# Two-layer graph network with relation-typed and edge-attribute messages summed by target

A Trainium2 kernel in Tile, and a series of changes to it. Each change is traced through the code, then its result is given.

The first layer gathers source rows with `P_`, multiplies them on `T_` with one-hot relation and window matrices, and adds the products into two alternating `tables`; the second layer does the like with edge attributes and an MLP. `InOrder` puts every instruction issued through `V_`, `S_`, `T_`, `Q_` or `P_` behind the one before it on that engine, so the order in which Python generators are stepped becomes the order on the engine. In each inner step of `first_layer` the generators `open_step`, `fresh` and `coming` advance: `fresh` starts the table of a later node block through `some`, and `coming` prepares the next part of the edges through `codes`. Both use a tile of tag `hT` with one slot, because `pa`, `hT`, `pT` and `pab` take 4 + 1 + 1 + 2 slots of `own_ps1`, all eight banks that the Trainium skill's page "PSUM — Partial Sum Buffer" gives a partition. The list `bank` is a build-time lock: whoever finds it filled yields in `take(bank)` until the holder clears it.

## The inputs

The reference program's inputs, by name, type and shape:

~~~text
x: float32 [12500, 64]
src: int32 [212500]
dst: int32 [212500]
edge_attr_8: float32 [212500, 8]
edge_type_16: int32 [212500]
L0_gnn_weight: float32 [16, 64, 64]
L1_gnn_W1: float32 [136, 64]
L1_gnn_b1: float32 [64]
L1_gnn_W2: float32 [64, 64]
L1_gnn_b2: float32 [64]
~~~

## The kernel

This version passes the check below. Parts that the changes do not touch are left out, as marked.

~~~python
from contextlib import ExitStack, contextmanager
import numpy as np
import concourse.bacc as bacc
import concourse.bass as bass
import concourse.tile as tile
from concourse import mybir
from concourse._compat import with_exitstack
from concourse.bass_utils import run_bass_kernel_spmd
from concourse.masks import make_identity, make_upper_triangular
F32 = mybir.dt.float32
BF16 = mybir.dt.bfloat16
I32 = mybir.dt.int32
AF = mybir.ActivationFunctionType
ALU = mybir.AluOpType
AX = mybir.AxisListType
ENG = mybir.EngineType
PSUM = bass.MemoryType.PSUM
DRAM = bass.MemoryType.DRAM
P = 128
N = 12500
D = 64
R = 16
EA = 8
E = 212500
EPS = 1e-5
NB = -(-N // P)
LB = 14
assert NB % LB == 0
FRONT = (6, 14, 14, 14, 14, 14, 12, 6, 4)
assert sum(FRONT) == NB
NT = 1664
EP = NT * P
PAD_DST = N
DA = D + 1
G = 4
W = 40
WT = 12
RW = R * WT
RH = R // 2
HW = RH * WT
AHEAD = 128
AHEAD2 = AHEAD + 28
NGR = NT // G
NTR = -(-E // P)
NTC = -(-(E - N) // P)
NGC = -(-NTC // G)
ROW = 208
WIN = 224
CL = 202
PARTS = EP // (P * ROW)
UPTO = [0, 188, 384, 580, 776, 972, 1168, 1364, 2 * -(-NTC // 2)]
PMAX = max(b - a for a, b in zip(UPTO, UPTO[1:]))
EC = EP - N + P * 8 // 5 + 7
LROW = 416
LWIN = 672
LN = 32
LPARTS = EP // (P * LROW)
LOOPS_UPTO = [0, 2560, 5632, 8704, NB * P]
SRC = 1 << 14
MOVE = 1 << 19
L1_PE, L1_ADD = (2, 1), (5, 2)
L2_Z, L2_HID, L2_PE, L2_ADD = (3, 1), (4, 1), (6, 1), (9, 1)
def turns(lag, n):
    most, least = lag
    of = {}
    for g in range(n):
        of.setdefault(g + max(least, min(most, most - (g - (n - 40)) // 4)), []).append(g)
    return of
NW = NB * P + W
BS = 2
GS2 = 17
SLACK = 2
SN = BS * P
NFIN = NB // BS + 1
BLOCKS = [(BS * k, BS) for k in range(NFIN - 2)] + [(NB - 2, 1), (NB - 1, 1)]
NREG = NFIN - 3
FIN = [-(-GS2 * (k + 1) // 2) + SLACK - 1 for k in range(NREG)] + [408, 412, NGR - 1]
STEP = [sum(f < g for f in FIN) for g in range(NGR)]
# ... lines 79 to 98 left out
LEAST, MOST = bounds()
W3 = 3 * W
A9 = 9 * EA
ACH = 512
RG = 8
RB = 4
NCH = 8
NG = NT // P
SB = 8
NS = -(-((EP + NB * (P - 1)) // P) // SB) * SB
NSB = NS // SB
CH = 17
assert NSB % CH == 0
JT = -(-NS // P)
REC = 4 + EA
def bc(ap, axis, n, shape):
    return ap.unsqueeze(axis).to_broadcast(shape)
# ... lines 116 to 118 left out
):
    nc = tc.nc
    V, S, G_, T = nc.vector, nc.scalar, nc.gpsimd, nc.tensor
    keep = ctx.enter_context(tc.tile_pool(name="keep", bufs=1))
    dram = ctx.enter_context(tc.tile_pool(name="dram", bufs=1, space=DRAM))
    h_rows = dram.tile([NB * P, D], F32, name="h_rows")
    a_rows = dram.tile([NB * P, D], F32, name="a_rows")
    b_rows = dram.tile([NW, 3 * D], BF16, name="b_rows")
    attr_p = dram.tile([3, EA, EP], BF16, name="attr_p")
    dst_l = dram.tile([NGR, G * P], BF16, name="dst_l")
    edges_c = dram.tile([EC * 2, 1], I32, name="edges_c")
    t_loop = dram.tile([NB * P, 1], F32, name="t_loop")
    ident = keep.tile([P, P], F32, name="ident")
    make_identity(nc, ident)
    iota_n = keep.tile([P, P], F32, name="iota_n")
    G_.iota(iota_n, pattern=[[1, P]], base=0, channel_multiplier=0, allow_small_or_imprecise_dtypes=True)
    eps = keep.tile([P, 1], F32, name="eps")
    V.memset(eps, EPS)
    x_sb = keep.tile([P, NB * D], F32, name="x_sb")
    x3 = x_sb.rearrange("p (b d) -> p b d", d=D)
    tail = N - (NB - 1) * P
    def load_x():
        V.memset(x3[:, NB - 1, :], 0.0)
        for k, nb in enumerate(FRONT):
            b0 = sum(FRONT[:k])
            full = min(b0 + nb, NB - 1)
            nc.sync.dma_start(x3[:, b0:full, :], x[b0 * P : full * P].rearrange("(b p) d -> p b d", p=P))
        nc.sync.dma_start(x3[:tail, NB - 1, :], x[(NB - 1) * P :])
    flag = keep.tile([1, 1], I32, name="flag")
    NCK = 3 * PARTS + 4 * LPARTS + 3
    odds = keep.tile([P, NCK], F32, name="odds")
    V.memset(odds, 0.0)
    odds_of = iter([odds[:, k : k + 1] for k in range(NCK)])
    iota_s = keep.tile([P, RW], F32, name="iota_s")
    G_.iota(iota_s, pattern=[[1, RW]], base=0, channel_multiplier=0, allow_small_or_imprecise_dtypes=True)
    neg_w = keep.tile([W3, 1], F32, name="neg_w")
    G_.iota(neg_w, pattern=[[0, 1]], base=0, channel_multiplier=-1, allow_small_or_imprecise_dtypes=True)
    for k in (2, 1):
        part_k = keep.tile([W3, 1], F32, name=f"part{k}")
# ... lines 158 to 162 left out
    def stats(pool, b0, nb, name, V=V):
        st = pool.tile([P, nb, 6], F32, name=f"{name}_st")
        mv = pool.tile([P, nb, 2], F32, name=f"{name}_mv")
        rs = pool.tile([P, 2, nb], F32, name=f"{name}_rs")
# ... lines 167 to 173 left out
    def layer_norm(pool, b0, nb, name):
        shape = [P, nb, D]
        mv, rs = stats(pool, b0, nb, name)
        h = pool.tile(shape, F32, name=f"{name}_h")
        V.tensor_tensor(h, x3[:, b0 : b0 + nb, :], bc(mv[:, :, 0], 2, D, shape), op=ALU.subtract)
        V.scalar_tensor_tensor(h, h, 0.0, bc(rs, 2, D, shape), op0=ALU.max, op1=ALU.mult)
        return h
    def front(wk):
        def rows_of_sources(b0, nb):
            mv, rs = stats(wk, b0, nb, "r")
            off = wk.tile([P, nb], F32, name="r_off")
            V.scalar_tensor_tensor(off, mv[:, :, 0], -1.0, rs, op0=ALU.mult, op1=ALU.mult)
            h = wk.tile([P, nb, D], F32, name="r_h", bufs=4)
# ... lines 187 to 189 left out
            if on_s < nb:
# ... lines 191 to 193 left out
                V.scalar_tensor_tensor(h[:, v, :], h[:, v, :], 0.0, bc(rs[:, v], 2, D, shape), op0=ALU.max, op1=ALU.mult)
            nc.sync.dma_start(h_rows[b0 * P : (b0 + nb) * P, :].rearrange("(b p) c -> p b c", p=P), h)
        for k, nb in enumerate(FRONT):
            yield rows_of_sources(sum(FRONT[:k]), nb)
    def in_order():
        with ExitStack() as c2:
            own = c2.enter_context(tc.tile_pool(name="own", bufs=1))
            land = c2.enter_context(tc.tile_pool(name="land", bufs=14))
            c3 = c2.enter_context(ExitStack())
            prep = c3.enter_context(tc.tile_pool(name="prep", bufs=2))
            last_ins = {}
            @contextmanager
            def behind(engine):
                with ExitStack() as st:
                    if engine in last_ins:
                        st.enter_context(tc.issue_after(last_ins[engine].ins))
                    yield
            class InOrder:
                def __init__(self, engine):
                    self.engine = engine
                def __getattr__(self, name):
                    def issue(*args, **kw):
                        with behind(self.engine):
                            last_ins[self.engine] = getattr(self.engine, name)(*args, **kw)
                        return last_ins[self.engine]
                    return issue
            V_, S_, T_, Q_, P_ = (InOrder(e) for e in (V, S, T, nc.sync, G_))
            def load_rows(c, Q):
                w = prep.tile([P, 3, WIN + 1], I32, name="c_in")
                Q.dma_start(w, rows_c[c])
                return w, first_of(rows_c[c], Q)
            def first_of(rows, Q):
                d = prep.tile([P // 2, 2], I32, name="r_first")
                Q.dma_start(d, rows[:, 0, :1].rearrange("(h p) o -> p (h o)", h=2))
                return d
            rows_0 = load_rows(0, nc.sync)
            load_x()
            tables = [own.tile([P, RH, SN + AHEAD], F32, name=f"table{k}") for k in range(2)]
            src_c = own.tile([P, UPTO[-1]], I32, name="src_c")
            rsel = own.tile([P, RH], F32, name="rsel")
            G_.iota(rsel, pattern=[[2, RH]], base=0, channel_multiplier=0, allow_small_or_imprecise_dtypes=True)
            V.tensor_single_scalar(rsel[D:], rsel[D:], 1.0, op=ALU.add)
            place_c = own.tile([P // 2, PARTS, 2], F32, name="place_c")
# ... lines 237 to 243 left out
            none = own.tile([1, NB * P - N], F32, name="none")
            V.memset(none, -1.0)
            nc.scalar.dma_start(t_loop[N:, :].rearrange("n o -> o n"), none)
            wrel = own.tile([P, RH, D], F32, name="wrel")
            for k in range(2):
                nc.scalar.dma_start(wrel[k * D : (k + 1) * D], w_rel[k::2].rearrange("r i o -> i r o"))
            local = own.tile([P, NT], F32, name="local")
            sums = [own.tile([DA, SN + AHEAD2], F32, name=f"sums{k}") for k in range(2)]
            first_row = own.tile([1, NGR], I32, name="first_row")
            nc.scalar.dma_start(first_row, first.unsqueeze(0))
            src_i = own.tile([P, NT], I32, name="src_i")
            nc.scalar.dma_start(src_i, src_t)
            place_row = own.tile([1, NGR], I32, name="place_row")
            nc.scalar.dma_start(place_row, step_t[::G].unsqueeze(0))
            w1ab = own.tile([P, 2, D], F32, name="w1ab")
            for k in range(2):
                nc.scalar.dma_start(w1ab[k * D : (k + 1) * D], w1[: 2 * D].rearrange("(k i) o -> i k o", k=2))
            b1_bc = own.tile([P, D], F32, name="b1_bc")
            nc.scalar.dma_start(b1_bc, b1.unsqueeze(0).to_broadcast([P, D]))
            w2b = own.tile([DA, D], F32, name="w2b")
            nc.scalar.dma_start(w2b[:D, :], w2)
            nc.scalar.dma_start(w2b[D:DA, :], b2.unsqueeze(0))
            w1c = own.tile([EA, D], F32, name="w1c")
            w1c_p = own.tile([EA, 3, D], BF16, name="w1c_p")
            w1c_9 = own.tile([A9, D], BF16, name="w1c_9")
# ... lines 269 to 276 left out
            NHID = 6
            hid = [own.tile([P, G, DA], F32, name=f"hid{k}") for k in range(NHID)]
            for t in hid:
                V.memset(t[:, :, D:], 1.0)
            zero = own.tile([W, 3 * D], BF16, name="zero")
            V.memset(zero, 0.0)
            nc.scalar.dma_start(b_rows[NB * P :, :], zero)
            def rest(n):
                for _ in range(n):
                    yield
            def local_targets():
                n = NGR // RB
                d = prep.tile([n, RB, G * P], I32, name="local_d", bufs=1)
                f = prep.tile([n, RB], I32, name="local_f", bufs=1)
                o = prep.tile([n, RB, G * P], BF16, name="local_o", bufs=1)
# ... lines 292 to 305 left out
            def locals_of(c):
                n = NT // NCH
                cs = slice(c * n, (c + 1) * n)
                d = prep.tile([P, n], I32, name="local_e", bufs=1)
                f = prep.tile([P, n // G], I32, name="local_w", bufs=1)
# ... lines 311 to 320 left out
            def attributes(c):
                k = P // EA
                cols = lambda t: t.rearrange("i (k e) -> i k e", k=k)[:, :, c * ACH : (c + 1) * ACH]
                a = wk.tile([P, ACH], F32, name="attr_a")
                rest = wk.tile([P, ACH], F32, name="attr_r")
                parts = wk.tile([P, 3, ACH], BF16, name="attr_p")
# ... lines 327 to 339 left out
            def compact(c, rows, V, rest):
                d0 = prep.tile([P, 1], F32, name="c_d0")
                few = prep.tile([P, 1], F32, name="c_few")
                rows, firsts = rows
                at = prep.tile([P // 2, 2], F32, name="c_at")
                to = prep.tile([P // 2, 2], I32, name="c_to")
                f = prep.tile([P, 3, WIN + 1], F32, name="c_f", bufs=1)
                v = prep.tile([P, WIN], I32, name="c_v", bufs=1)
                move = prep.tile([P, WIN], I32, name="c_move", bufs=1)
                w = prep.tile([P, CL, 2], I32, name="c_out")
                dst_w, src_w, typ_w = rows[:, 0, :], rows[:, 1, :WIN], rows[:, 2, :WIN]
                past, m, word = f[:, 0, :], f[:, 1, :WIN], f[:, 2, :WIN]
                V.tensor_copy(d0, dst_w[:, :1])
                V.tensor_scalar(past, dst_w, d0, None, op0=ALU.subtract)
                yield
                V.tensor_tensor(m, past[:, 1:], past[:, :WIN], op=ALU.is_equal)
                V.tensor_tensor(m, m, past[:, :WIN], op=ALU.mult)
                yield
                V.tensor_scalar(word, typ_w, 1.0, 0.0, op0=ALU.add, op1=ALU.max)
                V.tensor_scalar(word, word, float(R + 1), float(SRC), op0=ALU.min, op1=ALU.mult)
                yield
                V.tensor_tensor(word, word, src_w, op=ALU.add)
                V.scalar_tensor_tensor(v, m, float(MOVE), word, op0=ALU.mult, op1=ALU.add)
                yield
                V.tensor_single_scalar(next(odds_of), past[:, WIN - 1 : WIN], float(WIN - 1 - CL), op=ALU.is_gt)
                V.tensor_single_scalar(few, past[:, ROW : ROW + 1], float(ROW - CL), op=ALU.is_lt)
                V.scalar_tensor_tensor(
                    next(odds_of), dst_w[:, ROW : ROW + 1], float(N), few, op0=ALU.is_lt, op1=ALU.mult
                )
                V.tensor_tensor(at, place_c[:, c, :], firsts, op=ALU.subtract)
                V.tensor_scalar(at, at, 0.0, float(EC - CL), op0=ALU.max, op1=ALU.min)
                V.tensor_single_scalar(to, at, 2.0, op=ALU.mult)
                yield
                for k in range(5):
                    n = 1 << k
                    V.tensor_single_scalar(move, v, MOVE << k, op=ALU.bitwise_and)
                    V.copy_predicated(v[:, : WIN - n], move[:, n:], v[:, n:])
                    yield
                V.tensor_single_scalar(w[:, :, 0], v[:, :CL], MOVE - 1, op=ALU.bitwise_and)
                V.tensor_single_scalar(move[:, :CL], v[:, :CL], 19, op=ALU.logical_shift_right)
                yield
                V.tensor_scalar(w[:, :, 1], move[:, :CL], d0, None, op0=ALU.add)
                yield from rest(8)
                yield from store(edges_c, to, w.rearrange("p c k -> p (c k)"), rest)
            def store(table, to, rows, rest):
                for half in range(2):
                    P_.indirect_dma_start(
                        out=table[:, :],
                        out_offset=bass.IndirectOffsetOnAxis(ap=to[:, half : half + 1], axis=0),
                        in_=rows[half * P // 2 : (half + 1) * P // 2],
                        in_offset=None,
                    )
                    yield from rest(16)
            def load_loops(q):
                w = prep.tile([P, 3, LWIN + 1], I32, name="l_in", bufs=1)
                Q_.dma_start(w, rows_l[q])
                return w, first_of(rows_l[q], Q_)
            def loops(q, rows):
                d0 = prep.tile([P, 1], F32, name="l_d0")
                few = prep.tile([P, 1], F32, name="l_few")
                rows, firsts = rows
                to = prep.tile([P // 2, 2], I32, name="l_to")
                f = prep.tile([P, 4, LWIN + 1], F32, name="l_f", bufs=1)
                top = prep.tile([P, LN], F32, name="l_top")
                top_i = prep.tile([P, LN], I32, name="l_top_i")
                dst_w, src_w, typ_w = rows[:, 0, :], rows[:, 1, :LWIN], rows[:, 2, :LWIN]
                past, ends, key, typ = f[:, 0, :], f[:, 1, :LWIN], f[:, 2, :LWIN], f[:, 3, :LWIN]
                V_.tensor_copy(d0, dst_w[:, :1])
                V_.tensor_scalar(past, dst_w, d0, None, op0=ALU.subtract)
                yield
                V_.tensor_tensor(ends, past[:, 1:], past[:, :LWIN], op=ALU.subtract)
                yield
                V_.tensor_scalar(typ, typ_w, 1.0, 0.0, op0=ALU.add, op1=ALU.max)
                yield
                V_.tensor_scalar(key, past[:, :LWIN], -32.0, 32.0 * 64, op0=ALU.mult, op1=ALU.add)
                yield
                V_.scalar_tensor_tensor(key, typ, float(R + 1), key, op0=ALU.min, op1=ALU.add)
                yield
                V_.scalar_tensor_tensor(key, ends, 1.0, key, op0=ALU.is_equal, op1=ALU.mult)
                yield
                own_w = slice(0, LROW)
                V_.scalar_tensor_tensor(
                    typ[:, own_w], ends[:, own_w], -1.0, ends[:, own_w], op0=ALU.add, op1=ALU.mult, accum_out=next(odds_of)
                )
                yield
                V_.tensor_tensor(typ[:, own_w], src_w[:, own_w], dst_w[:, own_w], op=ALU.not_equal)
                yield
                V_.scalar_tensor_tensor(
                    typ[:, own_w], typ[:, own_w], 1.0, ends[:, own_w], op0=ALU.mult, op1=ALU.mult, accum_out=next(odds_of)
                )
                V_.tensor_single_scalar(next(odds_of), past[:, LROW : LROW + 1], float(LN), op=ALU.is_gt)
                V_.tensor_single_scalar(few, past[:, LWIN:], float(LN), op=ALU.is_lt)
                V_.scalar_tensor_tensor(next(odds_of), dst_w[:, LWIN:], float(N), few, op0=ALU.is_lt, op1=ALU.mult)
                V_.tensor_scalar(to, firsts, 0.0, float(NB * P - LN), op0=ALU.max, op1=ALU.min)
                yield
                for k in range(0, LN, 8):
                    V_.max(out=top[:, k : k + 8], in_=key)
                    yield
                    if k + 8 < LN:
                        V_.match_replace(out=key, in_to_replace=top[:, k : k + 8], in_values=key, imm_value=0.0)
                        yield
                V_.tensor_copy(top_i, top)
                V_.tensor_single_scalar(top_i, top_i, 31, op=ALU.bitwise_and)
                V_.tensor_scalar(top, top_i, -1.0, None, op0=ALU.add)
                yield from rest(8)
                yield from store(t_loop, to, top, rest)
                stored.append(q)
                yield
            stored = []
            def load_tiles(c, Q):
                b0, b1 = UPTO[c], UPTO[c + 1]
                n = b1 - b0
                q = prep.tile([PMAX // 2, 2, P, 2], I32, name="t_in")
                row = prep.tile([1, 2, PMAX], I32, name="t_row")
# ... lines 454 to 458 left out
            def codes(c, q, row, psA, V, S, T, rest):
                b0, nt = UPTO[c], UPTO[c + 1] - UPTO[c]
                n = nt // 2
                i_ = prep.tile([PMAX // 2, 3, 2, P], I32, name="t_i", bufs=1)
                f = prep.tile([PMAX // 2, 3, 2, P], F32, name="t_f", bufs=1)
                most = prep.tile([PMAX // 2, 1], F32, name="t_most")
                code = prep.tile([P, PMAX], F32, name="code")
                places = prep.tile([1, PMAX], I32, name="places")
# ... lines 467 to 477 left out
                V.tensor_tensor(most[:n], d[:, 0, P - 1 :], d[:, 1, P - 1 :], op=ALU.max)
                V.tensor_single_scalar(next(odds_of)[:n], most[:n], float(WT), op=ALU.is_ge)
                yield
                V.scalar_tensor_tensor(d, rel, float(WT // 2), d, op0=ALU.mult, op1=ALU.add)
# ... lines 482 to 494 left out
                yield from take(bank)
                turned = psA.tile([P, 2, 2, PMAX // 2], F32, name="hT", bufs=1)
# ... lines 497 to 503 left out
                bank.clear()
                yield
            bank = []
            def take(bank):
                while bank:
                    yield
                bank.append(1)
            def gather(table, idx, g, last):
                t = land.tile([P, G, D], F32, name="rows")
                tiles = [i for i in range(G) if g * G + i < last]
                for i in tiles:
                    k = g * G + i
                    P_.indirect_dma_start(
                        out=t[:, i, :],
                        out_offset=None,
                        in_=table,
                        in_offset=bass.IndirectOffsetOnAxis(ap=idx[:, k : k + 1], axis=0),
                    )
                return t, len(tiles)
            def relations(code, k, n):
                off = wk.tile([P, G, RW], BF16, name="off_r")
                oh = wk.tile([P, G, RW], F32, name="oh_r", bufs=L1_PE[0] + 2)
                for i in range(n):
                    S_.activation(off[:, i, :], iota_s, AF.Abs, bias=code[:, k + i : k + i + 1])
                S_.activation(oh[:, :n, :], off[:, :n, :], AF.Relu, bias=1.0, scale=-1.0)
                return oh
            def windows(row, k, top, engine, n=RG):
                with behind(engine.engine):
# ... lines 532 to 537 left out
                    )
                return vals
            def go_on(k):
                n = BLOCKS[k][1] * P
                S_.copy(tables[(k + 1) % 2][:, :, :AHEAD], tables[k % 2][:, :, n : n + AHEAD])
            def finish(k, psA):
# ... lines 544 to 548 left out
                pT = psA.tile([P, BS, D], F32, name="pT", bufs=1)
# ... lines 550 to 563 left out
                st = wk.tile([P, nb, 6], F32, name="s_st")
                mv = wk.tile([P, nb, 2], F32, name="s_mv")
                rs = wk.tile([P, 2, nb], F32, name="s_rs")
                h = wk.tile([P, nb, D], F32, name="s_h")
# ... lines 568 to 578 left out
                hT_p = psA.tile([P, P], F32, name="pab", bufs=2)
# ... lines 580 to 582 left out
                hT = wk.tile([P, P], F32, name="hT")
                S_.copy(hT[:rows, :], hT_p[:rows, :])
                yield from rest(2)
                ab = wk.tile([P, 2, BS, D], F32, name="ab")
                bp = wk.tile([P, BS, 3, D], BF16, name="bp")
                pabs = []
                for i in range(nb):
                    pab = psA.tile([P, 2, D], F32, name="pab", bufs=2)
# ... lines 591 to 602 left out
                rows = slice(b0 * P, (b0 + nb) * P)
                Q_.dma_start(a_rows[rows, :].rearrange("(b p) d -> p b d", p=P), ab[:, 0, :nb, :])
                yield
                b_f, bp = ab[:, 1, :nb, :], bp[:, :nb]
# ... lines 607 to 611 left out
                yield
                Q_.dma_start(
                    b_rows[rows, :].rearrange("(b p) c -> p b c", p=P), bp.rearrange("p b k d -> p b (k d)")
                )
            codes_of = {}
            def begin(k, psA):
                b0 = BLOCKS[k][0] + (1 if k else 0)
                n = min(b0 + 2, NB) - b0
                yield from some(tables[k % 2], AHEAD if k else 0, b0, n, psA)
            def some(t, at, b0, n, psA):
                if n <= 0:
                    return
                assert (b0 + n) * P <= LOOPS_UPTO[len(stored)]
                rows = slice(b0 * P, (b0 + n) * P)
                h = prep.tile([P, BS, D], F32, name="b_h")
                rel = prep.tile([P, BS * P], F32, name="b_rel")
                Q_.dma_start(h[:, :n], h_rows[rows, :].rearrange("(b p) d -> p b d", p=P))
                Q_.dma_start(rel[:, : n * P], t_loop[rows, :].rearrange("n o -> o n").to_broadcast([P, n * P]))
                yield from rest(12)
                yield from take(bank)
                turned = psA.tile([P, BS * P], F32, name="hT", bufs=1)
# ... lines 633 to 642 left out
                for r in range(RH):
# ... lines 644 to 651 left out
                    if r + 1 == RH:
                        bank.clear()
                    yield
            def verdict(psA):
                span = prep.tile([NGR // G, 2, G], I32, name="v_span", bufs=1)
                bad = prep.tile([NGR // G, G], F32, name="v_bad", bufs=1)
                lim = prep.tile([1, 2, 2, max(len(LEAST), len(MOST))], I32, name="v_lim", bufs=1)
                bad_l = prep.tile([1, max(len(LEAST), len(MOST))], F32, name="v_bad_l", bufs=1)
                count = prep.tile([P, 1], F32, name="v_count", bufs=1)
                one = prep.tile([P, 1], F32, name="v_one", bufs=1)
                Q_.dma_start(span[:, 0, :], first.rearrange("(n g) -> n g", g=G))
                Q_.dma_start(span[:, 1, :], last.rearrange("(n g) -> n g", g=G))
                Q_.dma_start(lim[:, 0, :, : len(LEAST)], least.unsqueeze(0))
                Q_.dma_start(lim[:, 1, :, : len(MOST)], most.unsqueeze(0))
                V_.memset(one, 1.0)
                yield from rest(8)
                V_.scalar_tensor_tensor(
                    bad, span[:, 1, :], -float(W), span[:, 0, :], op0=ALU.add, op1=ALU.is_ge,
                    accum_out=next(odds_of)[: NGR // G],
                )
                for k, (n, op) in enumerate(((len(LEAST), ALU.is_lt), (len(MOST), ALU.is_gt))):
                    V_.scalar_tensor_tensor(
                        bad_l[:, :n], lim[:, k, 0, :n], 0.0, lim[:, k, 1, :n], op0=ALU.add, op1=op,
                        accum_out=next(odds_of)[:1],
                    )
                assert not list(odds_of)
                V_.tensor_single_scalar(odds, odds, 0.0, op=ALU.not_equal)
                V_.tensor_reduce(count, odds, axis=AX.X, op=ALU.add)
                yield from rest(4)
                all_p = psA.tile([1, 1], F32, name="pab", bufs=2)
                T_.matmul(all_p, lhsT=one, rhs=count, start=True, stop=True)
                yield from rest(4)
                V_.tensor_copy(flag, all_p)
                yield
            def chain(*parts):
                for part in parts:
                    yield from part
            def prepare(c, psA):
                rows = load_rows(c, Q_)
                yield from rest(6)
                yield from compact(c, rows, V_, rest)
                yield from rest(16)
                q, row = load_tiles(c, Q_)
                yield from rest(10)
                yield from codes(c, q, row, psA, V_, S_, T_, rest)
            def more_loops(q):
                rows = load_loops(q)
                yield from rest(8)
                yield from loops(q, rows)
            def beside_part(c, psA):
                if c + 1 < PARTS:
                    yield from prepare(c + 1, psA)
                if c % 2 == 0 and c < 6:
                    yield from more_loops(c // 2 + 1)
                if c == 1:
                    yield from local_targets()
                yield from locals_of(c)
                if c + 1 == PARTS:
                    yield from verdict(psA)
            def first_layer(psA, loops_0):
                for _ in loops(0, loops_0):
                    pass
                for _ in chain(begin(0, psA), some(tables[0], SN, BS, 1, psA), begin(1, psA)):
                    pass
                open_step, beside, coming, fresh = iter(()), iter(()), iter(()), iter(())
                n_of, oh_of, rows_of, pa_of = {}, {}, {}, {}
                of_pe, of_add = turns(L1_PE, NGC), turns(L1_ADD, NGC)
                chunk = 0
                def part_of(g):
                    c = sum(g * G >= b for b in UPTO[1:])
                    return c, g * G - UPTO[c]
                def products(g, i):
                    for half in range(2):
                        T_.matmul(
                            pa_of[g][half * D : (half + 1) * D, i, :],
                            lhsT=rows_of[g][:, i, :],
                            rhs=oh_of[g][:, i, half * HW : (half + 1) * HW],
                            start=True,
                            stop=True,
                        )
                def add(a, i):
                    k = a * G + i
                    if i < n_of[a]:
# ... lines 735 to 739 left out
                        to = tables[STEP1[a] % 2][:, :, bass.ds(at.pop(k), WT)]
                        V_.tensor_tensor(to, to, pa_of[a][:, i, :].rearrange("p (r n) -> p r n", r=RH), op=ALU.add)
                at = {}
                for it in range(NGC + L1_ADD[1]):
                    g = it
                    if g < NGC:
                        c, kc = part_of(g)
                        if kc == 0:
                            for _ in coming:
                                next(fresh, None)
                            coming = beside_part(c, psA)
                        if g % 12 == 6 and chunk < EP // (P // EA) // ACH:
                            for _ in beside:
                                pass
                            beside = attributes(chunk)
                            chunk += 1
# ... lines 756 to 758 left out
                    for g in now:
                        pa_of[g] = psA.tile([P, G, HW], F32, name="pa", bufs=4)
                    for j in range(max(len(now), len(adds))):
                        for i in range(G):
# ... lines 763 to 768 left out
                            for _ in range(1 if a <= FIN1[NREG - 1] else 2 if a <= FIN1[NFIN - 2] else 3):
                                next(open_step, None)
                            next(fresh, None)
                            next(coming, None)
                            if i % 2:
                                next(beside, None)
                        if j < len(adds) and adds[j] in FIN1:
                            k = FIN1.index(adds[j])
                            for _ in open_step:
                                pass
                            for _ in fresh:
                                next(coming, None)
# ... lines 781 to 783 left out
                            if k + 2 < NFIN:
                                fresh = chain(rest(14), begin(k + 2, psA))
                for _ in coming:
                    pass
                for _ in beside:
                    pass
                for _ in open_step:
                    pass
            def results(k, ps):
                (b0, nb), t = BLOCKS[k], sums[k % 2]
                po = ps.tile([P, BS, D], F32, name="po", bufs=1)
# ... lines 795 to 798 left out
                o = wk2.tile([P, BS, D], F32, name="o", bufs=3)
# ... lines 800 to 811 left out
            def second_layer(ps):
                iota_p = ps.tile([P, W], F32, name="iota_p", bufs=1)
# ... lines 814 to 818 left out
                for it in range(NGR + L2_ADD[1]):
                    g = it
                    if g < NGR:
                        if g % RG == 0:
                            at_b.update(enumerate(windows(first_row, g, PAD_DST, Q_), g))
                        if g % RB == 0:
                            local_bc = wk2.tile([W3, RB * G * P], BF16, name="local_bc", bufs=3)
# ... lines 826 to 831 left out
                        if n:
                            bw = wk2.tile([W3, D], BF16, name="bw", bufs=10)
# ... lines 834 to 836 left out
                            at9 = wk2.tile([A9, G * P], BF16, name="at9", bufs=10)
# ... lines 838 to 844 left out
                            off = wk2.tile([W3, G * P], BF16, name="off")
                            ohT = wk2.tile([W3, G * P], BF16, name="ohT", bufs=6)
# ... lines 847 to 850 left out
                            if g % 2 == 0:
                                pz = ps.tile([P, 2, G, D], F32, name="pz", bufs=4)
# ... lines 853 to 857 left out
                    for g in of_z.get(it, []):
                        n = n_of[g]
                        if n:
                            hid_of[g] = wk2.tile([P, G, D], F32, name="z", bufs=3)
                            V_.tensor_tensor(hid_of[g][:, :n, :], pz_of.pop(g)[:, :n, :], a_of.pop(g)[:, :n, :], op=ALU.add)
                    for g in of_hid.get(it, []):
                        n = n_of[g]
                        if n:
# ... lines 866 to 868 left out
                            oh_of[g] = wk2.tile([P, G, W], F32, name="oh", bufs=5)
# ... lines 870 to 875 left out
                    for g in of_pe.get(it, []):
                        n = n_of[g]
                        if n:
                            if g % 4 == 0:
                                pa = ps.tile([DA, 4, W], F32, name="pa", bufs=2)
# ... lines 881 to 901 left out
            with tc.tile_pool(name="own_ps1", bufs=1, space=PSUM) as psA:
                with tc.tile_pool(name="front", bufs=2) as fr:
# ... lines 904 to 916 left out
                wk = c3.enter_context(tc.tile_pool(name="first_wk", bufs=2))
                first_layer(psA, loops_0)
            c3.close()
            wk2 = c2.enter_context(tc.tile_pool(name="second_wk", bufs=2))
            last_ins.clear()
            with tc.tile_pool(name="own_ps2", bufs=1, space=PSUM) as psB:
                second_layer(psB)
    def in_any_order():
        load_x()
        with ExitStack() as c0:
            rel_rows = dram.tile([NB * P, R * D], F32, name="rel_rows")
            rel_table = rel_rows.rearrange("n (r d) -> (n r) d", r=R)
            recs = dram.tile([P * NS, REC], I32, name="recs")
            blk_dram = dram.tile([2, P * JT], I32, name="blk_dram")
            recs_by_part = recs.rearrange("(p j) w -> p (j w)", p=P)
            early = c0.enter_context(tc.tile_pool(name="early", bufs=1))
            blk_row = early.tile([1, 2, P * JT], I32, name="blk_row")
            with ExitStack() as c1:
                big = c1.enter_context(tc.tile_pool(name="p1big", bufs=1))
                wk = c1.enter_context(tc.tile_pool(name="p1wk", bufs=2))
                ps1 = c1.enter_context(tc.tile_pool(name="p1ps1", bufs=1, space=PSUM))
                ps2 = c1.enter_context(tc.tile_pool(name="p1ps2", bufs=2, space=PSUM))
                upper = big.tile([P, P], BF16, name="upper")
                make_upper_triangular(nc, upper, val=1.0, diag=False)
                ones = big.tile([P, P], BF16, name="ones")
                V.memset(ones, 1.0)
                pick = big.tile([P, 2 * P - 1], BF16, name="pick")
                V.memset(pick, 0.0)
                V.memset(pick[:, P - 1 : P], 1.0)
                iota_b = big.tile([P, NB], BF16, name="iota_b")
                G_.iota(iota_b, pattern=[[1, NB]], base=0, channel_multiplier=0, allow_small_or_imprecise_dtypes=True)
                wrel = big.tile([D, R, D], F32, name="wrel")
                nc.scalar.dma_start(wrel, w_rel.rearrange("r i o -> i r o"))
                dst_i = big.tile([P, NT], I32, name="dst_i")
                src_i = big.tile([P, NT], I32, name="src_i")
                typ_i = big.tile([P, NT], I32, name="typ_i")
# ... lines 953 to 955 left out
                tmp_i = big.tile([P, NT], I32, name="tmp_i")
                hi = big.tile([P, NT], BF16, name="hi")
                lo = big.tile([P, NT], F32, name="lo")
# ... lines 959 to 962 left out
                ok = big.tile([P, NT], F32, name="ok")
                typ_f = big.tile([P, NT], F32, name="typ_f")
                row_f = big.tile([P, NT], F32, name="row_f")
# ... lines 966 to 972 left out
                fill = big.tile([P, NS // SB, REC], I32, name="fill")
# ... lines 974 to 978 left out
                OB = 16
                def one_hot(t0):
                    oh = wk.tile([P, OB, NB], BF16, name="oh", bufs=3)
                    V.tensor_tensor(
                        oh,
                        bc(hi[:, t0 : t0 + OB], 2, NB, [P, OB, NB]),
                        bc(iota_b, 1, OB, [P, OB, NB]),
                        op=ALU.is_equal,
                    )
                    return oh
                cnt = big.tile([P, NG, NB], BF16, name="cnt")
                for g in range(NG):
                    pc = ps1.tile([P, NB], F32, name="pc")
# ... lines 992 to 996 left out
                pt = ps1.tile([P, NB], F32, name="pc")
                for g in range(NG):
                    T.matmul(pt, lhsT=ones, rhs=cnt[:, g, :], start=(g == 0), stop=(g == NG - 1))
                tot = big.tile([P, 4, NB], F32, name="tot")
                tot_i = big.tile([P, NB], I32, name="tot_i")
# ... lines 1002 to 1009 left out
                jt = big.tile([P, JT], F32, name="jt")
                G_.iota(jt, pattern=[[1, JT]], base=0, channel_multiplier=JT, allow_small_or_imprecise_dtypes=True)
                ends = big.tile([P, JT, NB], F32, name="ends")
                V.tensor_tensor(ends, bc(jt, 2, NB, [P, JT, NB]), bc(tot[:, 2, :], 1, JT, [P, JT, NB]), op=ALU.is_ge)
                blk = big.tile([P, JT], F32, name="blk")
                V.tensor_reduce(blk, ends, axis=AX.X, op=ALU.add)
                blk_i = big.tile([P, 2, JT], I32, name="blk_i")
# ... lines 1017 to 1020 left out
                offs = big.tile([P, NG, NB], F32, name="offs")
                for g in range(NG):
                    po = ps1.tile([P, NB], F32, name="pc")
# ... lines 1024 to 1027 left out
                LB = 14
                hs = {}
                def relation_products(b):
# ... lines 1031 to 1033 left out
                    hT_p = ps1.tile([D, P], F32, name="hT_p")
                    T.transpose(hT_p, h[:, b % LB, :], ident)
                    hT = wk.tile([D, P], F32, name="hT")
                    S.copy(hT, hT_p)
                    pr = ps1.tile([P, R * D], F32, name="pr")
# ... lines 1039 to 1047 left out
                    rows = wk.tile([P, R * D], F32, name="rows", bufs=3)
# ... lines 1049 to 1051 left out
                CB = 13
                n_batches = NT // OB
                for q in range(n_batches):
                    t0 = q * OB
                    if q % CB == 0:
                        cs = slice(t0, t0 + CB * OB)
                        at = wk.tile([P, CB * OB, EA], F32, name="at")
                        nc.scalar.dma_start(at, attr.rearrange("(p j) w -> p j w", p=P)[:, cs, :])
                        rec = wk.tile([P, CB * OB, REC], I32, name="rec")
# ... lines 1061 to 1066 left out
                    slot = wk.tile([P, OB], F32, name="slot")
                    for half in range(2):
                        pp = ps2.tile([P, 2, 512], F32, name="pp")
# ... lines 1070 to 1087 left out
                        sel = wk.tile([P, 2, 4 * NB], F32, name="sel")
# ... lines 1089 to 1100 left out
                    si = wk.tile([P, 4, OB], I32, name="si", bufs=4)
# ... lines 1102 to 1117 left out
            def load_records(pool, c):
                t = pool.tile([P, CH * SB, REC], I32, name="rc")
                w = CH * SB * REC
                nc.sync.dma_start(t.rearrange("p j w -> p (j w)"), recs_by_part[:, c * w : (c + 1) * w])
                return t
            def targets(pool, rc, j0):
                oh = pool.tile([P, SB, P], F32, name="ohn", bufs=2)
                V.tensor_tensor(
                    oh,
                    bc(rc[:, j0 : j0 + SB, 2].bitcast(F32), 2, P, [P, SB, P]),
                    bc(iota_n, 1, SB, [P, SB, P]),
                    op=ALU.is_equal,
                )
                return oh
            def gather(pool, table, rc, j0, col):
                t = pool.tile([P, SB, D], F32, name="rows_of", bufs=4)
                for i in range(SB):
                    G_.indirect_dma_start(
                        out=t[:, i, :],
                        out_offset=None,
                        in_=table,
                        in_offset=bass.IndirectOffsetOnAxis(ap=rc[:, j0 + i, col : col + 1], axis=0),
                    )
                return t
# ... lines 1142 to 1151 left out
            with ExitStack() as c2:
                wk = c2.enter_context(tc.tile_pool(name="p2wk", bufs=2))
                ps = c2.enter_context(tc.tile_pool(name="p2ps", bufs=3, space=PSUM))
                for sb in range(NSB):
# ... lines 1156 to 1160 left out
                    pa = ps.tile([P, SB, D], F32, name="pa")
# ... lines 1162 to 1167 left out
            late = c0.enter_context(tc.tile_pool(name="late", bufs=1))
            b_sb = late.tile([P, NB * D], F32, name="b_sb")
            agg = late.tile([P, NB * DA], F32, name="agg")
            V.memset(agg, 0.0)
            w1ab = late.tile([D, 2, D], F32, name="w1ab")
            nc.scalar.dma_start(w1ab, w1[: 2 * D].rearrange("(k i) o -> i k o", k=2))
            w1c = late.tile([SB * EA, SB, D], F32, name="w1c")
# ... lines 1175 to 1177 left out
            b1_bc = late.tile([P, D], F32, name="b1_bc")
            nc.scalar.dma_start(b1_bc, b1.unsqueeze(0).to_broadcast([P, D]))
            w2b = late.tile([DA, D], F32, name="w2b")
            nc.scalar.dma_start(w2b[:D, :], w2)
            nc.scalar.dma_start(w2b[D:DA, :], b2.unsqueeze(0))
            with ExitStack() as c3:
                wk = c3.enter_context(tc.tile_pool(name="p3wk", bufs=2))
                ps = c3.enter_context(tc.tile_pool(name="p3ps", bufs=2, space=PSUM))
                LB = 14
                for b0 in range(0, NB, LB):
                    h = layer_norm(wk, b0, LB, "s")
                    a_st = wk.tile([P, LB, D], F32, name="a_st")
                    for b in range(0, LB, 2):
                        hT_p = ps.tile([D, 2, P], F32, name="hT_p")
                        for k in range(2):
                            T.transpose(hT_p[:, k, :], h[:, b + k, :], ident)
                        hT = wk.tile([D, 2, P], F32, name="hT")
                        S.copy(hT, hT_p)
                        pab = ps.tile([P, 2, 2, D], F32, name="pab")
# ... lines 1197 to 1212 left out
            with ExitStack() as c4:
                wk = c4.enter_context(tc.tile_pool(name="p4wk", bufs=2))
                ps1 = c4.enter_context(tc.tile_pool(name="p4ps1", bufs=1, space=PSUM))
                ps = c4.enter_context(tc.tile_pool(name="p4ps", bufs=2, space=PSUM))
                hid = [wk.tile([P, SB, DA], F32, name=f"hid{k}", bufs=1) for k in range(3)]
                for t in hid:
                    V.memset(t, 1.0)
                for sb in range(NSB):
# ... lines 1221 to 1225 left out
                    atT_p = ps1.tile([SB * EA, P], F32, name="atT_p")
                    at8 = wk.tile([P, SB, EA], F32, name="at8")
                    S.copy(at8, rc[:, j0 : j0 + SB, 4:].bitcast(F32))
                    T.transpose(atT_p, at8.rearrange("p j w -> p (j w)"), ident)
                    atT = wk.tile([SB * EA, P], F32, name="atT")
                    S.copy(atT, atT_p)
                    ohT = wk.tile([P, SB, P], F32, name="ohT")
                    for q in range(2):
                        ohT_p = ps.tile([P, 4, P], F32, name="ohT_p")
# ... lines 1235 to 1238 left out
                    pz = ps1.tile([P, SB, D], F32, name="pz")
# ... lines 1240 to 1242 left out
                    z = wk.tile([P, SB, D], F32, name="z")
# ... lines 1244 to 1247 left out
                    for q in range(2):
                        pg = ps.tile([P, 4, DA], F32, name="pg")
# ... lines 1250 to 1254 left out
            with ExitStack() as c5:
                wk = c5.enter_context(tc.tile_pool(name="p5wk", bufs=3))
                ps = c5.enter_context(tc.tile_pool(name="p5ps", bufs=2, space=PSUM))
                LB = 7
                for b0 in range(0, NB, LB):
                    po = ps.tile([P, LB, D], F32, name="po")
                    for b in range(LB):
                        at = (b0 + b) * DA
                        gT_p = ps.tile([DA, P], F32, name="gT_p")
                        T.transpose(gT_p, agg[:, at : at + DA], ident)
                        gT = wk.tile([DA, P], F32, name="gT")
                        S.copy(gT, gT_p)
                        T.matmul(po[:, b, :], lhsT=gT, rhs=w2b, start=True, stop=True)
                    o = wk.tile([P, LB, D], F32, name="o")
# ... lines 1269 to 1279 left out
def kernel(x, src, dst, edge_attr_8, edge_type_16, L0_gnn_weight, L1_gnn_W1, L1_gnn_b1, L1_gnn_W2, L1_gnn_b2):
    def padded(a, value, n=EP):
        a = np.asarray(a)
        p = np.full((n, *a.shape[1:]), value, a.dtype)
        p[:E] = a
        return p
    def by_tile(a):
        return np.ascontiguousarray(a.reshape(NT, P).T)
    dst_p = padded(dst, PAD_DST, EP + 2 * LROW)
    src_p, typ_p, attr_p = padded(src, 0, len(dst_p)), padded(edge_type_16, -1, len(dst_p)), padded(edge_attr_8, 0)
    def rows(parts, row, width):
        order = np.arange(parts * P).reshape(parts, P // 2, 2).transpose(0, 2, 1).reshape(-1)
        at = order[:, None] * row + np.arange(width + 1)
        return np.ascontiguousarray(
            np.stack([a[at] for a in (dst_p, src_p, typ_p)], 1).reshape(parts, P, 3, width + 1)
        )
    def limits(of):
        at, limit = np.array(of, np.int32).T
        return np.stack([dst_p[at], limit.astype(dst_p.dtype)])
# ... lines 1299 to 1326 left out
    aps = {
        name: nc.dram_tensor(f"in_{name}", a.shape, mybir.dt.from_np(a.dtype), kind="ExternalInput").ap()
        for name, a in arrays.items()
    }
    out = nc.dram_tensor("out_0", (N, D), F32, kind="ExternalOutput").ap()
# ... lines 1332 to 1336 left out
~~~

## The check

Each version is built for the chip and then run in the instruction-level simulator with its race detector on. The run must end, and the outputs must be finite and agree with the reference within bounds. A version can fail by a data race (a PSUM bank conflict among them), a semaphore race, a deadlock, NaN or inf, wrong values, a read of memory that it has not written, or a refusal by the build. The simulator fills memory that was never written with NaN and refuses most reads of bytes that still belong to an earlier tile. Tile gives a tile its slot at its first write; tiles of one tag take their slots in the order in which the code first writes them, while other ready work may be reordered; a deadlock over slots is found when the kernel is built.

## Change 1, to the kernel above

~~~diff
--- before.py
+++ after.py
@@ -492,7 +492,6 @@
                     places[:, :nt], places[:, :nt], 0.0, float(SN + AHEAD - WT), op0=ALU.max, op1=ALU.min
                 )
                 yield from rest(2)
-                yield from take(bank)
                 turned = psA.tile([P, 2, 2, PMAX // 2], F32, name="hT", bufs=1)
                 for k, t in enumerate((sf, d)):
                     for i in range(2):
@@ -501,13 +500,7 @@
                 yield from rest(2)
                 V.tensor_copy(src_c[:, b0 : b0 + nt].rearrange("p (r i) -> p i r", i=2), turned[:, 0, :, :n])
                 S.copy(code[:, :nt].rearrange("p (r i) -> p i r", i=2), turned[:, 1, :, :n])
-                bank.clear()
-                yield
-            bank = []
-            def take(bank):
-                while bank:
-                    yield
-                bank.append(1)
+                yield
             def gather(table, idx, g, last):
                 t = land.tile([P, G, D], F32, name="rows")
                 tiles = [i for i in range(G) if g * G + i < last]
@@ -628,7 +621,6 @@
                 Q_.dma_start(h[:, :n], h_rows[rows, :].rearrange("(b p) d -> p b d", p=P))
                 Q_.dma_start(rel[:, : n * P], t_loop[rows, :].rearrange("n o -> o n").to_broadcast([P, n * P]))
                 yield from rest(12)
-                yield from take(bank)
                 turned = psA.tile([P, BS * P], F32, name="hT", bufs=1)
                 for i in range(n):
                     for half in range(2):
@@ -649,8 +641,6 @@
                         op0=ALU.is_equal,
                         op1=ALU.mult,
                     )
-                    if r + 1 == RH:
-                        bank.clear()
                     yield
             def verdict(psA):
                 span = prep.tile([NGR // G, 2, G], I32, name="v_span", bufs=1)
@@ -746,7 +736,7 @@
                         c, kc = part_of(g)
                         if kc == 0:
                             for _ in coming:
-                                next(fresh, None)
+                                pass
                             coming = beside_part(c, psA)
                         if g % 12 == 6 and chunk < EP // (P // EA) // ACH:
                             for _ in beside:
@@ -777,7 +767,7 @@
                             for _ in open_step:
                                 pass
                             for _ in fresh:
-                                next(coming, None)
+                                pass
                             if k + 1 < NFIN:
                                 go_on(k)
                             open_step = finish(k, psA)
~~~

The change removes the `bank` lock around `turned` in `codes` and `some`, and the drains of `coming` and `fresh` no longer advance each other. Two things are to be checked: whether the single `hT` slot passes between interleaved `codes` and `some` without `T_` and `V_` waiting on each other in a circle, and whether each drain issues everything its generator needs without advancing the other.

`turned` has `name="hT", bufs=1`, and each inner step calls `next(fresh, None)`, then `next(coming, None)`. `fresh` yields 14 + 12 times before `some` writes its tile, then twice in `rest(2)`, then once per relation, 8 times. With 391 groups for 49 pairs of node blocks, a block has 8 groups, 32 steps, so the tile is open as each block ends. Parts 1 to 6 have 49 groups, so the write of `codes` slides four steps against the blocks per part, and within seven parts the two meet.

With `some` past its own writes but before relation 0, the `T_` writes of `codes` wait for the slot until relation 7 has read. Four yields after the first of these writes the copy to `src_c` is issued on `V_`, ahead of relations 4 to 7. The copy waits for `T_`, `T_` for the slot, the slot for relations behind the copy. With `codes` first and its copy behind relation 0 of `some`, the circle is the same. `T_` stops, and `rows` fills its 14 slots.

Without the lock no generator loops on another, so both drains end. The circle over `hT` remains.

Verdict: it deadlocks.

Result: the version deadlocked.

~~~text
DeadlockException: Deadlock detected!
Tile hT_4267 (needed by I-4268, InstMatmult from kernel.py::217) is waiting for a slot of tag 'hT' (without tag= or offset=, a tile's tag is its name) of pool 'own_ps1' (bufs=1); all of that tag's slots are held by hT_4254.
Tile rows_4906 (needed by I-4909, InstDMACopy from kernel.py::217) is waiting for a slot of tag 'rows' (without tag= or offset=, a tile's tag is its name) of pool 'land' (bufs=14); all of that tag's slots are held by rows_4148, rows_4213, rows_4274, rows_4342, rows_4385, rows_4443, rows_4484, rows_4559, rows_4594, rows_4649, rows_4698, rows_4766, rows_4804, rows_4864.
If the tiles on a line above must be live at the same time, raise bufs= for their tag or give some of them another tag.
  line 1322, in kernel: with tile.TileContext(nc) as tc:
~~~

## Change 2, to the kernel above

~~~diff
--- before.py
+++ after.py
@@ -746,7 +746,7 @@
                         c, kc = part_of(g)
                         if kc == 0:
                             for _ in coming:
-                                next(fresh, None)
+                                pass
                             coming = beside_part(c, psA)
                         if g % 12 == 6 and chunk < EP // (P // EA) // ACH:
                             for _ in beside:
@@ -777,7 +777,7 @@
                             for _ in open_step:
                                 pass
                             for _ in fresh:
-                                next(coming, None)
+                                pass
                             if k + 1 < NFIN:
                                 go_on(k)
                             open_step = finish(k, psA)
~~~

The change keeps the `bank` lock, but the loop that drains `coming` no longer advances `fresh`, and the loop that drains `fresh` no longer advances `coming`. Two things are to be checked: whether `some` in `fresh` never holds `bank` while the drain of `coming` reaches `take(bank)`, and whether `codes` in `coming` never holds `bank` while the drain of `fresh` reaches `take(bank)`.

Before `codes`, `prepare` yields 6 + 51 + 16 + 10 = 83 times; the 51 of `compact` are 11, `rest(8)` and two `rest(16)`. The adds lag five groups, so the first part gives `coming` at least 42 x 4 = 168 steps, and parts 1 to 6 give 196. At least 85 remain for `codes`, whose printed pauses are a few yields. Each step advances `fresh` too, so a `some` that holds `bank` clears it after its 8 relations. `codes` therefore passes `take(bank)` in ordinary steps, and the drain at `kc == 0` finds only parts that never take it.

`codes` holds `bank` over four yields, two of them in `yield from rest(2)`. `fresh` reaches `take(bank)` after 14 + 12 = 26 yields and passes it after at most 30 with that wait. With 391 groups for 49 pairs of node blocks, a block has 8 groups, 32 steps, so the drain starts with `some` past its take. From group 341 on, `c + 1 < PARTS` is false and no `codes` exists.

The lock puts all readers of one `hT` tile ahead of the next tile's writes.

Verdict: it passes the check.

Result: the version passed the check.

## Change 3, on top of change 2

~~~diff
--- before.py
+++ after.py
@@ -777,7 +777,7 @@
                             for _ in open_step:
                                 pass
                             for _ in fresh:
-                                pass
+                                next(coming, None)
                             if k + 1 < NFIN:
                                 go_on(k)
                             open_step = finish(k, psA)
~~~

The change makes the drain of `fresh` advance `coming` again at each step, while the drain of `coming` still advances nothing else. Two things are to be checked: whether the drain of `fresh` always brings a `codes` that holds `bank` to its `bank.clear()`, and whether the drain of `coming` at `kc == 0` never meets a `bank` held by a suspended `some`.

After its take, `codes` yields four times, the last two in `yield from rest(2)`, then issues both copies and `bank.clear()`. In the drain, a `some` that finds `bank` filled yields from `while bank:`, and each such yield is one turn of the loop, which calls `next(coming, None)`. At most four turns bring the holder to `bank.clear()`, and the next turn lets `some` in. In the other direction, a `codes` that finds `bank` filled only yields, while `some` walks its 8 relations and clears it at `r + 1 == RH`. The drain ends either way.

Before `codes`, `prepare` yields 6 + 51 + 16 + 10 = 83 times. A part gives `coming` at least 42 x 4 = 168 steps, and the drains of `fresh` add more, so 85 or more are left for `codes`. A holding `some` is stepped beside it and lasts 10 steps. `take(bank)` is thus passed before `kc == 0` returns, and what is left of `beside_part` never takes `bank`.

All readers of one `hT` tile stand ahead of the next tile's writes on `V_`, `S_` and `T_`, so the slot is freed by work already in front.

Verdict: it passes the check.

Result: the version passed the check.

## Change 4, on top of change 2

~~~diff
--- before.py
+++ after.py
@@ -218,15 +218,15 @@
                         return last_ins[self.engine]
                     return issue
             V_, S_, T_, Q_, P_ = (InOrder(e) for e in (V, S, T, nc.sync, G_))
-            def load_rows(c, Q):
+            def load_rows(c):
                 w = prep.tile([P, 3, WIN + 1], I32, name="c_in")
-                Q.dma_start(w, rows_c[c])
-                return w, first_of(rows_c[c], Q)
-            def first_of(rows, Q):
+                nc.sync.dma_start(w, rows_c[c])
+                return w, first_of(rows_c[c])
+            def first_of(rows):
                 d = prep.tile([P // 2, 2], I32, name="r_first")
-                Q.dma_start(d, rows[:, 0, :1].rearrange("(h p) o -> p (h o)", h=2))
+                nc.sync.dma_start(d, rows[:, 0, :1].rearrange("(h p) o -> p (h o)", h=2))
                 return d
-            rows_0 = load_rows(0, nc.sync)
+            rows_0 = load_rows(0)
             load_x()
             tables = [own.tile([P, RH, SN + AHEAD], F32, name=f"table{k}") for k in range(2)]
             src_c = own.tile([P, UPTO[-1]], I32, name="src_c")
@@ -393,7 +393,7 @@
             def load_loops(q):
                 w = prep.tile([P, 3, LWIN + 1], I32, name="l_in", bufs=1)
                 Q_.dma_start(w, rows_l[q])
-                return w, first_of(rows_l[q], Q_)
+                return w, first_of(rows_l[q])
             def loops(q, rows):
                 d0 = prep.tile([P, 1], F32, name="l_d0")
                 few = prep.tile([P, 1], F32, name="l_few")
@@ -492,7 +492,6 @@
                     places[:, :nt], places[:, :nt], 0.0, float(SN + AHEAD - WT), op0=ALU.max, op1=ALU.min
                 )
                 yield from rest(2)
-                yield from take(bank)
                 turned = psA.tile([P, 2, 2, PMAX // 2], F32, name="hT", bufs=1)
                 for k, t in enumerate((sf, d)):
                     for i in range(2):
@@ -501,13 +500,7 @@
                 yield from rest(2)
                 V.tensor_copy(src_c[:, b0 : b0 + nt].rearrange("p (r i) -> p i r", i=2), turned[:, 0, :, :n])
                 S.copy(code[:, :nt].rearrange("p (r i) -> p i r", i=2), turned[:, 1, :, :n])
-                bank.clear()
-                yield
-            bank = []
-            def take(bank):
-                while bank:
-                    yield
-                bank.append(1)
+                yield
             def gather(table, idx, g, last):
                 t = land.tile([P, G, D], F32, name="rows")
                 tiles = [i for i in range(G) if g * G + i < last]
@@ -628,7 +621,6 @@
                 Q_.dma_start(h[:, :n], h_rows[rows, :].rearrange("(b p) d -> p b d", p=P))
                 Q_.dma_start(rel[:, : n * P], t_loop[rows, :].rearrange("n o -> o n").to_broadcast([P, n * P]))
                 yield from rest(12)
-                yield from take(bank)
                 turned = psA.tile([P, BS * P], F32, name="hT", bufs=1)
                 for i in range(n):
                     for half in range(2):
@@ -649,8 +641,6 @@
                         op0=ALU.is_equal,
                         op1=ALU.mult,
                     )
-                    if r + 1 == RH:
-                        bank.clear()
                     yield
             def verdict(psA):
                 span = prep.tile([NGR // G, 2, G], I32, name="v_span", bufs=1)
@@ -687,7 +677,7 @@
                 for part in parts:
                     yield from part
             def prepare(c, psA):
-                rows = load_rows(c, Q_)
+                rows = load_rows(c)
                 yield from rest(6)
                 yield from compact(c, rows, V_, rest)
                 yield from rest(16)
~~~

The change removes the `bank` lock and issues the loads of `load_rows` and `first_of` through `nc.sync` instead of `Q_`, with both drains still advancing one generator only. Two things are to be checked: whether the one `hT` slot changes hands between `codes` and `some` without a circular wait among the in-order engines, and whether `c_in` and `r_first` slots are reused safely without `Q_` order.

The tag `hT` has one slot for the `turned` of `codes` and of `some`. `some` writes it after 26 yields of `fresh` and reads it over 8 relation steps. With 391 groups for 49 pairs of node blocks, a block offers 32 steps, so the tile is open in the last of them; parts 1 to 6 have 49 groups, which moves the write of `codes` four steps against the blocks each time, and within seven parts they meet.

When `codes` writes after `some` has written but before relation 0, its `T_` writes wait for the slot. Its `V.tensor_copy` on `V_`, four yields after the first of them, waits for `T_`; relations 4 to 7 stand behind that copy; the slot waits for them. If `codes` holds the slot first and its copy stands behind relation 0 of `some`, which waits for `T_`, the circle is the same. `T_` stops, and `rows` fills 14 slots.

`c_in` and `r_first` have two slots each. Tile keeps first writes of a tag in code order and frees a slot after its readers, so dropping `Q_` overwrites nothing. Their `V_` readers are stuck, so later loads also wait, as a consequence.

Verdict: it deadlocks.

Result: the version deadlocked.

~~~text
DeadlockException: Deadlock detected!
Tile r_first_8283 (needed by I-8284, InstDMACopy from kernel.py::227) is waiting for a slot of tag 'r_first' (without tag= or offset=, a tile's tag is its name) of pool 'prep' (bufs=2); all of that tag's slots are held by r_first_5667, r_first_6958.
Tile c_in_10851 (needed by I-10852, InstDMACopy from kernel.py::223) is waiting for a slot of tag 'c_in' (without tag= or offset=, a tile's tag is its name) of pool 'prep' (bufs=2); all of that tag's slots are held by c_in_5665, c_in_8281.
Tile hT_4267 (needed by I-4268, InstMatmult from kernel.py::217) is waiting for a slot of tag 'hT' (without tag= or offset=, a tile's tag is its name) of pool 'own_ps1' (bufs=1); all of that tag's slots are held by hT_4254.
[cut]
~~~

## Change 5, on top of change 3

~~~diff
--- before.py
+++ after.py
@@ -492,7 +492,6 @@
                     places[:, :nt], places[:, :nt], 0.0, float(SN + AHEAD - WT), op0=ALU.max, op1=ALU.min
                 )
                 yield from rest(2)
-                yield from take(bank)
                 turned = psA.tile([P, 2, 2, PMAX // 2], F32, name="hT", bufs=1)
                 for k, t in enumerate((sf, d)):
                     for i in range(2):
@@ -501,13 +500,7 @@
                 yield from rest(2)
                 V.tensor_copy(src_c[:, b0 : b0 + nt].rearrange("p (r i) -> p i r", i=2), turned[:, 0, :, :n])
                 S.copy(code[:, :nt].rearrange("p (r i) -> p i r", i=2), turned[:, 1, :, :n])
-                bank.clear()
-                yield
-            bank = []
-            def take(bank):
-                while bank:
-                    yield
-                bank.append(1)
+                yield
             def gather(table, idx, g, last):
                 t = land.tile([P, G, D], F32, name="rows")
                 tiles = [i for i in range(G) if g * G + i < last]
@@ -628,7 +621,6 @@
                 Q_.dma_start(h[:, :n], h_rows[rows, :].rearrange("(b p) d -> p b d", p=P))
                 Q_.dma_start(rel[:, : n * P], t_loop[rows, :].rearrange("n o -> o n").to_broadcast([P, n * P]))
                 yield from rest(12)
-                yield from take(bank)
                 turned = psA.tile([P, BS * P], F32, name="hT", bufs=1)
                 for i in range(n):
                     for half in range(2):
@@ -649,8 +641,6 @@
                         op0=ALU.is_equal,
                         op1=ALU.mult,
                     )
-                    if r + 1 == RH:
-                        bank.clear()
                     yield
             def verdict(psA):
                 span = prep.tile([NGR // G, 2, G], I32, name="v_span", bufs=1)
~~~

The change removes the `bank` lock from `codes` and `some`, leaving the drain of `fresh` advancing `coming` and the drain of `coming` advancing nothing else. Two things are to be checked: whether every reader of `turned` in `some` can run when `codes` writes the next `hT` tile between them, and whether `codes` steps issued inside the drain of `fresh` leave `T_` and `V_` free of a circular wait.

`some` reads `turned` in 8 relation steps with a `yield` after each, and the tag `hT` has `bufs=1`. `fresh` spends 14 + 12 + 2 yields before that, and its drain steps `coming` too, so `coming` gets 36 calls per block of 8 groups, 391 groups being shared by 49 pairs of node blocks. In 9 of those 36 the tile is open with a relation still to be issued. Parts 1 to 6 have 49 groups, so the write of `codes` slides four steps against the blocks per part, and within seven parts it falls beside them.

`codes` then writes on `T_` with relations still unread, and waits for the slot. Four calls after its first write its `V.tensor_copy` enters `V_` ahead of the remaining relations. That copy needs the `T_` writes, these need the slot, and the slot needs the relations behind the copy. If `codes` opens first and its copy stands behind relation 0, which needs `T_`, the circle is the same.

Inside the drain each relation is followed by `next(coming, None)`, so the same order can arise there. `T_` never moves again, no product frees `rows`, and the 14 slots of `land` fill.

Verdict: it deadlocks.

Result: the version deadlocked.

~~~text
DeadlockException: Deadlock detected!
Tile hT_9375 (needed by I-9376, InstMatmult from kernel.py::217) is waiting for a slot of tag 'hT' (without tag= or offset=, a tile's tag is its name) of pool 'own_ps1' (bufs=1); all of that tag's slots are held by hT_9362.
Tile rows_9999 (needed by I-10002, InstDMACopy from kernel.py::217) is waiting for a slot of tag 'rows' (without tag= or offset=, a tile's tag is its name) of pool 'land' (bufs=14); all of that tag's slots are held by rows_9256, rows_9321, rows_9382, rows_9454, rows_9492, rows_9551, rows_9588, rows_9653, rows_9688, rows_9742, rows_9791, rows_9859, rows_9897, rows_9957.
If the tiles on a line above must be live at the same time, raise bufs= for their tag or give some of them another tag.
  line 1322, in kernel: with tile.TileContext(nc) as tc:
~~~

## Change 6, to the kernel above

~~~diff
--- before.py
+++ after.py
@@ -218,15 +218,15 @@
                         return last_ins[self.engine]
                     return issue
             V_, S_, T_, Q_, P_ = (InOrder(e) for e in (V, S, T, nc.sync, G_))
-            def load_rows(c, Q):
+            def load_rows(c):
                 w = prep.tile([P, 3, WIN + 1], I32, name="c_in")
-                Q.dma_start(w, rows_c[c])
-                return w, first_of(rows_c[c], Q)
-            def first_of(rows, Q):
+                nc.sync.dma_start(w, rows_c[c])
+                return w, first_of(rows_c[c])
+            def first_of(rows):
                 d = prep.tile([P // 2, 2], I32, name="r_first")
-                Q.dma_start(d, rows[:, 0, :1].rearrange("(h p) o -> p (h o)", h=2))
+                nc.sync.dma_start(d, rows[:, 0, :1].rearrange("(h p) o -> p (h o)", h=2))
                 return d
-            rows_0 = load_rows(0, nc.sync)
+            rows_0 = load_rows(0)
             load_x()
             tables = [own.tile([P, RH, SN + AHEAD], F32, name=f"table{k}") for k in range(2)]
             src_c = own.tile([P, UPTO[-1]], I32, name="src_c")
@@ -393,7 +393,7 @@
             def load_loops(q):
                 w = prep.tile([P, 3, LWIN + 1], I32, name="l_in", bufs=1)
                 Q_.dma_start(w, rows_l[q])
-                return w, first_of(rows_l[q], Q_)
+                return w, first_of(rows_l[q])
             def loops(q, rows):
                 d0 = prep.tile([P, 1], F32, name="l_d0")
                 few = prep.tile([P, 1], F32, name="l_few")
@@ -492,7 +492,6 @@
                     places[:, :nt], places[:, :nt], 0.0, float(SN + AHEAD - WT), op0=ALU.max, op1=ALU.min
                 )
                 yield from rest(2)
-                yield from take(bank)
                 turned = psA.tile([P, 2, 2, PMAX // 2], F32, name="hT", bufs=1)
                 for k, t in enumerate((sf, d)):
                     for i in range(2):
@@ -501,13 +500,7 @@
                 yield from rest(2)
                 V.tensor_copy(src_c[:, b0 : b0 + nt].rearrange("p (r i) -> p i r", i=2), turned[:, 0, :, :n])
                 S.copy(code[:, :nt].rearrange("p (r i) -> p i r", i=2), turned[:, 1, :, :n])
-                bank.clear()
-                yield
-            bank = []
-            def take(bank):
-                while bank:
-                    yield
-                bank.append(1)
+                yield
             def gather(table, idx, g, last):
                 t = land.tile([P, G, D], F32, name="rows")
                 tiles = [i for i in range(G) if g * G + i < last]
@@ -628,7 +621,6 @@
                 Q_.dma_start(h[:, :n], h_rows[rows, :].rearrange("(b p) d -> p b d", p=P))
                 Q_.dma_start(rel[:, : n * P], t_loop[rows, :].rearrange("n o -> o n").to_broadcast([P, n * P]))
                 yield from rest(12)
-                yield from take(bank)
                 turned = psA.tile([P, BS * P], F32, name="hT", bufs=1)
                 for i in range(n):
                     for half in range(2):
@@ -649,8 +641,6 @@
                         op0=ALU.is_equal,
                         op1=ALU.mult,
                     )
-                    if r + 1 == RH:
-                        bank.clear()
                     yield
             def verdict(psA):
                 span = prep.tile([NGR // G, 2, G], I32, name="v_span", bufs=1)
@@ -687,7 +677,7 @@
                 for part in parts:
                     yield from part
             def prepare(c, psA):
-                rows = load_rows(c, Q_)
+                rows = load_rows(c)
                 yield from rest(6)
                 yield from compact(c, rows, V_, rest)
                 yield from rest(16)
~~~

The change removes the `bank` lock and sends the loads of `load_rows` and `first_of` through `nc.sync` instead of `Q_`, while both drains keep advancing the other generator. Two things are to be checked: whether `r_first` and `c_in` slots are refilled only after their readers without `Q_` order, and whether interleaved `codes` and `some` share the one `hT` slot without a circular wait between `T_` and `V_`.

`c_in` and `r_first` have two slots each in `prep`, and `r_first` serves `load_rows` and `load_loops` alike. A slot is freed only after its readers, the `V_` instructions of `compact` and `loops`, and first writes of a tag keep code order. Loads on `nc.sync` may start early, but only into a free slot, so this place overwrites nothing.

`turned` in `codes` and `some` shares the single slot of `hT`. `some` holds it over 8 relation steps toward the end of a block of 8 groups (391 for 49 pairs of node blocks). Parts 1 to 6 have 49 groups, so `codes` slides four steps per part, and within seven parts its write meets an open tile. Its `T_` writes wait for the slot; its `V.tensor_copy`, four yields after the first of them, waits for them; relations issued on `V_` behind that copy must run before the slot is free. With `codes` first and its copy behind relation 0 of `some`, which needs `T_`, the circle is the same.

With `V_` and `T_` stopped, `r_first` and `c_in` keep both slots and `rows` fills 14.

Verdict: it deadlocks.

Result: the version deadlocked.

~~~text
DeadlockException: Deadlock detected!
Tile r_first_13476 (needed by I-13477, InstDMACopy from kernel.py::227) is waiting for a slot of tag 'r_first' (without tag= or offset=, a tile's tag is its name) of pool 'prep' (bufs=2); all of that tag's slots are held by r_first_10853, r_first_12011.
Tile c_in_16046 (needed by I-16047, InstDMACopy from kernel.py::223) is waiting for a slot of tag 'c_in' (without tag= or offset=, a tile's tag is its name) of pool 'prep' (bufs=2); all of that tag's slots are held by c_in_10851, c_in_13474.
Tile hT_9375 (needed by I-9376, InstMatmult from kernel.py::217) is waiting for a slot of tag 'hT' (without tag= or offset=, a tile's tag is its name) of pool 'own_ps1' (bufs=1); all of that tag's slots are held by hT_9362.
[cut]
~~~
